# A change to a kernel

A Trainium2 kernel in Tile for eight cores. Each change is traced through the code before it is run; then its result is given, and at the end why.

## The inputs

From the reference program:

~~~python
kernel_name = 'mk_adj_resnorm_d2_adj_512_10e2f9'
_drawn_inputs = setup_float32
def setup_float32(seed: int = 0):
    np.random.seed(seed)
    _w = jnp.asarray
    def _rec_inputs():
        import jax
        import jax.numpy as jnp
        _gk = jax.random.key(0)
        x = -0.0005207 + 1.001 * jax.random.normal(jax.random.fold_in(_gk, 1), (16, 1024, 512), jnp.float32)
        _w = (1.0 + jnp.arange(1024, dtype=jnp.float32)) ** -0.5
        _w = _w / _w.mean()
        _pij = jnp.clip(0.015625 * _w[:, None] * _w[None, :], 0.0, 1.0)
        _a = jax.random.uniform(jax.random.fold_in(_gk, 2), (16, 1024, 1024)) < _pij
        _a = jnp.logical_or(_a, jnp.eye(1024, dtype=bool))
        _af = _a.astype(jnp.float32)
        adj = _af
        return x, adj
    x, adj = _rec_inputs()
    def _L0_gnn_setup():
        import jax, jax.numpy as jnp
        import numpy as np
        N = 4096
        F_IN = 512
        UNITS = 64
        HEADS = 8
        NEG_BIG = -10000000000.0
        key = jax.random.key(0)
        ks = jax.random.split(key, 7)
        X = jax.random.normal(ks[0], (1, N, F_IN), dtype=jnp.float32)
        A = (jax.random.uniform(ks[1], (1, N, N)) < 0.008).astype(jnp.float32)
        A = jnp.maximum(A, jnp.eye(N, dtype=jnp.float32)[None])
        glorot = lambda k, shp: jax.random.uniform(k, shp, jnp.float32, -1.0, 1.0) * jnp.sqrt(6.0 / (shp[-2] + shp[-1]))
        W = glorot(ks[2], (HEADS, F_IN, UNITS))
        b = jnp.zeros((HEADS, UNITS), dtype=jnp.float32)
        a_self = glorot(ks[3], (HEADS, UNITS, 1))[..., 0]
        a_neigh = glorot(ks[4], (HEADS, UNITS, 1))[..., 0]
        return {'X': X, 'A': A, 'W': W, 'b': b, 'a_self': a_self, 'a_neigh': a_neigh}
    _L0_gnn_all = _L0_gnn_setup()
    _L0_gnn_in = {k: v for k, v in _L0_gnn_all.items() if k in ('W', 'b', 'a_self', 'a_neigh', )}
    del _L0_gnn_all
    def _L1_gnn_setup():
        import jax, jax.numpy as jnp
        import numpy as np
        EPS = 1e-06
        key = jax.random.key(0)
        k1, k2, k3 = jax.random.split(key, 3)
        B, N, F, O = (8, 4096, 512, 512)
        x = jax.random.normal(k1, (B, N, F), dtype=jnp.float32)
        adj = jax.random.uniform(k2, (B, N, N), dtype=jnp.float32)
        W = jax.random.normal(k3, (O, 2 * F), dtype=jnp.float32) * (1.0 / np.sqrt(2 * F))
        return {'x': x, 'adj': adj, 'W': W}
    _L1_gnn_all = _L1_gnn_setup()
    _L1_gnn_in = {k: v for k, v in _L1_gnn_all.items() if k in ('W', )}
    del _L1_gnn_all
    return {
        "x": x,
        "adj": adj,
        "L0_gnn_W": _L0_gnn_in["W"],
        "L0_gnn_b": _L0_gnn_in["b"],
        "L0_gnn_a_self": _L0_gnn_in["a_self"],
        "L0_gnn_a_neigh": _L0_gnn_in["a_neigh"],
        "L1_gnn_W": _L1_gnn_in["W"],
    }
def setup_float32(seed=0):
    import zlib
    import numpy as np
    out = dict(_drawn_inputs(seed))
    spreads = {'L0_gnn_b': (0.0, 0.1)}
    factors = {}
    for name, (base, spread) in spreads.items():
        noise = np.random.default_rng([zlib.crc32(name.encode()), seed]).standard_normal(out[name].shape)
        drawn = base * np.exp(spread * noise) if base else spread * noise
        out[name] = jnp.asarray(drawn.astype(out[name].dtype))
    for name, factor in factors.items():
        out[name] = (out[name] * factor).astype(out[name].dtype)
    return out
def setup_inputs():
    return {k: jnp.asarray(v).astype(jnp.bfloat16) for k, v in setup_float32(0).items()}
~~~

## The kernel

This version passes the check below.

~~~python
from concourse import mybir, bass
from concourse.libnrt import PhysicalAddress, get_dma_mask_from_physical, logical_to_physical_core_id
from concourse.masks import make_identity
bf16 = mybir.dt.bfloat16
f32 = mybir.dt.float32
ALU = mybir.AluOpType
AF = mybir.ActivationFunctionType
ENG = mybir.EngineType
N, F, H, U = 1024, 512, 8, 64
NT, KT = N // 128, F // 128
NG = 2
TYPES = {0: "DPDPDPDP", 1: "DMDMDMDM"}
BOUND = 50.0
def heads_of(g, kinds):
    return [h for h in range(H) if TYPES[g][h] in kinds]
def merge(main, side, start=0.0, end=1.0):
    n, m = len(main), len(side)
    k = 0
    for i, c in enumerate(main):
        c()
        due = m if end <= start else int(m * min(1.0, max(0.0, ((i + 1) / n - start) / (end - start))) + 1e-9)
        while k < due:
            side[k]()
            k += 1
    while k < m:
        side[k]()
        k += 1
def input_shard_spec():
    c = ("core_a", "core_b", "hbm")
    return {"x": (c, None, None), "adj": (c, None, None)}
def order_after(tc, later, earlier):
    tc.add_manual_dep(later.ins, earlier.ins.name,
                      mybir.DependencyInfo(mybir.DependencyClass.NoSync, mybir.DependencyReason.DATA),
                      reason="first matmul of the bank clears it")
def kernel(tc, ins, outs):
    nc = tc.nc
    x_d, adj_d, out = ins["x"], ins["adj"], outs[0]
    W0_d, b_d, as_d, an_d, W1_d = (ins["L0_gnn_W"], ins["L0_gnn_b"], ins["L0_gnn_a_self"], ins["L0_gnn_a_neigh"],
                                   ins["L1_gnn_W"])
    V, S, G, T_ = nc.vector, nc.scalar, nc.gpsimd, nc.tensor
    recv = nc.dram_tensor("recv", [7, NG * NT, 128, F], bf16)
    r_dram = nc.dram_tensor("r_rows", [NG, H, N], bf16)
    n_dram = nc.dram_tensor("n_rows", [NG, H, N], f32)
    with (
        tc.sbuf_pool(name="const", bufs=1) as cp,
        tc.sbuf_pool(name="big", bufs=1) as bp,
        tc.sbuf_pool(name="work", bufs=2) as wp,
        tc.sbuf_pool(name="small", bufs=4) as sp,
        tc.psum_pool(name="pg", bufs=4) as pg,
        tc.psum_pool(name="po", bufs=4) as po,
    ):
        ident = cp.tile([128, 128], bf16, name="ident")
        make_identity(nc, ident[:])
        ones = cp.tile([128, 128], bf16, name="ones")
        G.memset(ones[:], 1.0)
        eps_t = cp.tile([128, 1], f32, name="eps")
        G.memset(eps_t[:], 1e-5)
        brow = cp.tile([1, H * U], bf16, name="brow")
        a_s = cp.tile([128, 4], bf16, name="a_s")
        a_n = cp.tile([128, 4], bf16, name="a_n")
        ablk = cp.tile([128, 72], bf16, name="ablk")
        W0 = cp.tile([128, KT, H, U], bf16, name="W0")
        x_t = [bp.tile([128, NT, F], bf16, name="x%d" % g) for g in range(NG)]
        def load_x(g, eng):
            for q in range(2):
                eng.dma_start(out=x_t[g][:, 4 * q:4 * q + 4, :],
                              in_=x_d[g, 512 * q:512 * q + 512, :].rearrange("(t p) f -> p t f", p=128))
        a_nat = {}
        def load_a(g, eng):
            for ib in range(NT):
                a_nat[g, ib] = wp.tile([128, N], bf16, name="anat", bufs=10)
                eng.dma_start(out=a_nat[g, ib][:], in_=adj_d[g, ib * 128:ib * 128 + 128, :])
        for kt in range(KT):
            nc.scalar.dma_start(out=W0[:, kt, :, :],
                                in_=W0_d[:, kt * 128:kt * 128 + 128, :].rearrange("h p u -> p h u"))
        nc.gpsimd.dma_start(out=a_s[:], in_=as_d[:, :].rearrange("(a b) u -> (b u) a", b=2))
        nc.gpsimd.dma_start(out=a_n[:], in_=an_d[:, :].rearrange("(a b) u -> (b u) a", b=2))
        nc.gpsimd.dma_start(out=brow[:], in_=b_d[:, :].rearrange("(o h) u -> o (h u)", o=1))
        load_x(0, nc.sync)
        load_x(1, nc.sync)
        load_a(0, nc.sync)
        W1n = [wp.tile([128, 2, 2 * F], bf16, name="TD", bufs=4) for _ in range(2)]
        for q in range(2):
            nc.sync.dma_start(out=W1n[q][:],
                              in_=W1_d[256 * q:256 * q + 256, :].rearrange("(t p) f -> p t f", p=128))
        G.memset(ablk[:], 0.0)
        for b in range(2):
            G.tensor_copy(out=ablk[64 * b:64 * b + 64, b:b + 55:18], in_=a_s[64 * b:64 * b + 64, :])
            G.tensor_copy(out=ablk[64 * b:64 * b + 64, 8 + b:8 + b + 55:18], in_=a_n[64 * b:64 * b + 64, :])
        Wa = cp.tile([128, KT, 16], bf16, name="Wa")
        Wl = cp.tile([128, KT, 16], bf16, name="Wl")
        def make_wa():
            W0T = wp.tile([128, 4, F], bf16, name="TD", bufs=4)
            for hp in range(4):
                ps = pg.tile([128, F], bf16, name="g")
                for kt in range(KT):
                    T_.transpose(ps[:, kt * 128:kt * 128 + 128], W0[:, kt, 2 * hp:2 * hp + 2, :], ident[:])
                (S.copy if hp % 2 else V.tensor_copy)(out=W0T[:, hp, :], in_=ps[:])
            ps = pg.tile([128, KT, 16], f32, name="g")
            first = None
            for kt in range(KT):
                for hp in range(4):
                    mm = T_.matmul(ps[:, kt, :], lhsT=W0T[:, hp, kt * 128:kt * 128 + 128],
                                   rhs=ablk[:, 16 * hp:16 * hp + 16], start=first is None, stop=kt == 3 and hp == 3)
                    if first is not None:
                        order_after(tc, mm, first)
                    first = mm
            V.tensor_copy(out=Wa[:], in_=ps[:])
            V.tensor_tensor(out=Wl[:], in0=ps[:], in1=Wa[:], op=ALU.subtract)
        xT, w_, nw_, v1_, v_, r_, AT, fv, fb, R_ = {}, {}, {}, {}, {}, {}, {}, {}, {}, {}
        top = cp.tile([128, NG], f32, name="top")
        def x_transpose(g):
            xT[g] = bp.tile([128, KT, N], bf16, name="xT", bufs=2)
            for q in range(4):
                ps = pg.tile([128, KT, 256], bf16, name="g")
                for it in range(2):
                    for kt in range(KT):
                        T_.transpose(ps[:, kt, it * 128:it * 128 + 128],
                                     x_t[g][:, 2 * q + it, kt * 128:kt * 128 + 128], ident[:])
                (S.copy if q % 2 else V.tensor_copy)(out=xT[g][:, :, 256 * q:256 * q + 256], in_=ps[:])
        def scalars(g):
            ps = pg.tile([128, NT, 16], f32, name="g")
            prev = None
            for it in range(NT):
                for kt in range(KT):
                    mm = T_.matmul(ps[:, it, :], lhsT=xT[g][:, kt, it * 128:it * 128 + 128], rhs=Wa[:, kt, :],
                                   start=prev is None, stop=it == NT - 1 and kt == KT - 1)
                    if prev is not None:
                        order_after(tc, mm, prev)
                    prev = mm
            V.tensor_reduce(out=top[:, g:g + 1], in_=ps[:], axis=mybir.AxisListType.XY, op=ALU.max,
                            apply_absolute_value=True)
            sc = cp.tile([128, NT, 16], f32, name="sc%d" % g)
            V.tensor_scalar(out=sc[:], in0=ps[:], scalar1=BOUND, scalar2=-BOUND, op0=ALU.min, op1=ALU.max)
            r_[g] = cp.tile([128, NT, H], bf16, name="r%d" % g)
            w_[g] = cp.tile([128, NT, H], f32, name="w%d" % g)
            v1_[g] = cp.tile([128, NT, H], f32, name="v1%d" % g)
            v_[g] = cp.tile([128, NT, H], f32, name="v%d" % g)
            nw_[g] = cp.tile([128, NT, H], f32, name="nw%d" % g)
            S.activation(out=r_[g][:], in_=sc[:, :, 0:8], func=AF.Exp, scale=-0.8)
            S.activation(out=w_[g][:], in_=sc[:, :, 8:16], func=AF.Exp, scale=0.8)
            S.activation(out=v1_[g][:], in_=sc[:, :, 8:16], func=AF.Exp, scale=0.2)
            V.tensor_tensor(out=v_[g][:], in0=w_[g][:], in1=v1_[g][:], op=ALU.mult)
            V.tensor_scalar(out=nw_[g][:], in0=w_[g][:], scalar1=-1.0, scalar2=None, op0=ALU.mult)
            rr = wp.tile([H, N], bf16, name="rr", bufs=1)
            ps = pg.tile([H, N], bf16, name="g")
            for it in range(NT):
                T_.transpose(ps[:, it * 128:it * 128 + 128], r_[g][:, it, :], ident[:])
            S.copy(out=rr[:], in_=ps[:])
            nc.gpsimd.dma_start(out=r_dram[g], in_=rr[:])
        def load_r(g):
            for h in range(H):
                if TYPES[g][h] != "P":
                    R_[g, h] = wp.tile([128, N], bf16, name="R", bufs=6)
                    nc.gpsimd.dma_start(out=R_[g, h][:], in_=r_dram[g, h:h + 1, :].broadcast_to([128, N]))
        def exact_attention(g):
            sn = cp.tile([128, NT, 16], f32, name="sn")
            fh = cp.tile([128, NT, U], bf16, name="fh")
            with tc.For_i(0, NT, 1) as it:
                ps = pg.tile([128, 16], f32, name="g")
                for kt in range(KT):
                    for Wp in (Wa, Wl):
                        T_.matmul(ps[:], lhsT=xT[g][:, kt, bass.ds(it * 128, 128)], rhs=Wp[:, kt, :],
                                  start=kt == 0 and Wp is Wa, stop=kt == KT - 1 and Wp is Wl)
                V.tensor_copy(out=sn[:, bass.ds(it, 1), :], in_=ps[:].unsqueeze(1))
            for h in range(H):
                nc.sync.dma_start(out=n_dram[g, h].rearrange("(t p) -> p t", p=128), in_=sn[:, :, 8 + h])
            with tc.For_i(0, H, 1) as h:
                with tc.For_i(0, NT, 1) as jt:
                    ps = pg.tile([128, U], f32, name="g")
                    T_.matmul(ps[:], lhsT=ones[0:1, :], rhs=brow[:, bass.ds(h * U, U)], start=True, stop=False)
                    for kt in range(KT):
                        T_.matmul(ps[:], lhsT=xT[g][:, kt, bass.ds(jt * 128, 128)], rhs=W0[:, kt, bass.ds(h, 1), :],
                                  start=False, stop=kt == KT - 1)
                    V.tensor_copy(out=fh[:, bass.ds(jt, 1), :], in_=ps[:].unsqueeze(1))
                nb = wp.tile([128, N], f32, name="TP", bufs=4)
                nc.sync.dma_start(out=nb[:], in_=n_dram[g, bass.ds(h, 1), :].broadcast_to([128, N]))
                with tc.For_i(0, NT, 1) as it:
                    am = wp.tile([128, N], bf16, name="TP", bufs=4)
                    nc.sync.dma_start(out=am[:], in_=adj_d[g, bass.ds(it * 128, 128), :])
                    e = wp.tile([128, N], f32, name="TP", bufs=4)
                    mk = wp.tile([128, N], f32, name="TP", bufs=4)
                    p = wp.tile([128, N], bf16, name="diag")
                    pT = wp.tile([128, NT, 128], bf16, name="diag")
                    one = sp.tile([128, 4], f32, name="one")
                    V.tensor_copy(out=one[:, 0:1].unsqueeze(2), in_=sn[:, bass.ds(it, 1), bass.ds(h, 1)])
                    S.activation(out=e[:], in_=nb[:], func=AF.Identity, bias=one[:, 0:1])
                    V.scalar_tensor_tensor(out=e[:], in0=e[:], scalar=0.2, in1=e[:], op0=ALU.mult, op1=ALU.max)
                    V.tensor_scalar(out=mk[:], in0=am[:], scalar1=1e10, scalar2=-1e10, op0=ALU.mult, op1=ALU.add)
                    V.tensor_tensor(out=e[:], in0=e[:], in1=mk[:], op=ALU.add)
                    V.tensor_reduce(out=one[:, 1:2], in_=e[:], axis=mybir.AxisListType.X, op=ALU.max, negate=True)
                    S.activation(out=p[:], in_=e[:], func=AF.Exp, bias=one[:, 1:2], accum_out=one[:, 2:3])
                    V.reciprocal(out=one[:, 3:4], in_=one[:, 2:3])
                    ps = pg.tile([128, NT, 128], bf16, name="g")
                    for jt in range(NT):
                        T_.transpose(ps[:, jt, :], p[:, jt * 128:jt * 128 + 128], ident[:])
                    V.tensor_copy(out=pT[:], in_=ps[:])
                    ps = pg.tile([128, U], f32, name="g")
                    for jt in range(NT):
                        T_.matmul(ps[:], lhsT=pT[:, jt, :], rhs=fh[:, jt, :], start=jt == 0, stop=jt == NT - 1)
                    hb = sp.tile([128, 1, U], bf16, name="hx")
                    V.tensor_scalar(out=hb[:, 0, :], in0=ps[:], scalar1=one[:, 3:4], scalar2=0.0, op0=ALU.mult,
                                    op1=ALU.max)
                    xs = x_t[g][:, bass.ds(it, 1), bass.ds(h * U, U)]
                    V.tensor_tensor(out=xs, in0=xs, in1=hb[:], op=ALU.add)
        cnt = cp.tile([1, 1], mybir.dt.int32, name="cnt")
        def count_bad():
            bad = cp.tile([128, NG], bf16, name="bad")
            V.tensor_scalar(out=bad[:], in0=top[:], scalar1=BOUND, scalar2=None, op0=ALU.is_gt)
            ps = pg.tile([1, NG], f32, name="g")
            T_.matmul(ps[:], lhsT=ones[:, 0:1], rhs=bad[:], start=True, stop=True)
            tot = cp.tile([1, 1], f32, name="tot")
            V.tensor_reduce(out=tot[:], in_=ps[:], axis=mybir.AxisListType.X, op=ALU.add)
            V.tensor_copy(out=cnt[:], in_=tot[:])
        def guard():
            val = nc.values_load(cnt[0:1, 0:1], min_val=0, max_val=128 * NG)
            with tc.If(val > 0):
                for g in range(NG):
                    exact_attention(g)
                for g in range(NG):
                    V.memset(xT[g][:], 0.0)
                V.memset(brow[:], 0.0)
                V.memset(fv[0][:, :, :, 0:U], 0.0)
                V.memset(fb[0][:, :, :, 0:U], 0.0)
        def at_chunks(g):
            AT[g] = bp.tile([128, NT, N], bf16, name="AT%d" % g)
            def tr(ib):
                ps = pg.tile([128, NT, 128], bf16, name="g")
                for jt in range(NT):
                    T_.transpose(ps[:, jt, :], a_nat[g, ib][:, jt * 128:jt * 128 + 128], ident[:])
                (V.tensor_copy if g == 0 and ib % 2 else S.copy)(out=AT[g][:, :, ib * 128:ib * 128 + 128], in_=ps[:])
            return [lambda ib=ib: tr(ib) for ib in range(NT)]
        def feat_chunks(g):
            fv[g] = bp.tile([128, NT, H, U + 1], bf16, name="fv", bufs=2)
            fb[g] = bp.tile([128, NT, 4, U + 2], bf16, name="fb", bufs=2)
            G.memset(fb[g][:, :, :, U + 1:U + 2], 1.0)
            def one(jt):
                V.tensor_copy(out=fv[g][:, jt, :, U:U + 1], in_=v1_[g][:, jt, :].unsqueeze(2))
                V.tensor_copy(out=fb[g][:, jt, :, U:U + 1], in_=v_[g][:, jt, 1:8:2].unsqueeze(2))
                ps = pg.tile([128, H, U], f32, name="g")
                T_.matmul(ps[:], lhsT=ones[0:1, :], rhs=brow[:], start=True, stop=False)
                for kt in range(KT):
                    T_.matmul(ps[:], lhsT=xT[g][:, kt, jt * 128:jt * 128 + 128], rhs=W0[:, kt, :, :], start=False,
                              stop=kt == KT - 1)
                V.tensor_tensor(out=fv[g][:, jt, :, 0:U], in0=ps[:],
                                in1=v1_[g][:, jt, :].unsqueeze(2).broadcast_to([128, H, U]), op=ALU.mult)
                V.tensor_tensor(out=fb[g][:, jt, :, 0:U], in0=ps[:, 1:8:2, :],
                                in1=v_[g][:, jt, 1:8:2].unsqueeze(2).broadcast_to([128, 4, U]), op=ALU.mult)
            return [lambda jt=jt: one(jt) for jt in range(NT)]
        rdeg, deg, uT = {}, {}, {}
        def head_chunks(g, h):
            kind = TYPES[g][h]
            k = h // 2
            cols = U + 2 if h == 1 else U + 1
            st = {}
            def acc(it, lhsT, rhs, stop):
                b = it // 4
                mm = T_.matmul(st["O"][b][:, it % 4, 0:rhs.shape[-1]], lhsT=lhsT, rhs=rhs, start=b not in st,
                               stop=stop and it % 4 == 3)
                if b in st:
                    order_after(tc, mm, st[b])
                st[b] = mm
            def part(q):
                if q == 0 and kind == "P":
                    st["dg"] = wp.tile([128, NT, 128], bf16, name="diag")
                    for ib in range(NT):
                        V.tensor_scalar(out=st["dg"][:, ib, :], in0=ident[:], scalar1=r_[g][:, ib, h:h + 1],
                                        scalar2=None, op0=ALU.mult)
                if q == 0:
                    st["O"] = [po.tile([128, 4, U + 2], f32, name="O") for _ in range(2)]
                Tt = wp.tile([128, 2, N], bf16, name="TD" if kind == "D" else "TP", bufs=4)
                for e in range(2):
                    jt = 2 * q + e
                    if kind == "P":
                        for hf in range(2):
                            M = pg.tile([128, 512], f32, name="g")
                            for ib in range(4):
                                T_.matmul(M[:, ib * 128:ib * 128 + 128],
                                          lhsT=a_nat[g, 4 * hf + ib][:, jt * 128:jt * 128 + 128],
                                          rhs=st["dg"][:, 4 * hf + ib, :], start=ib == 0, stop=ib == 3)
                            S.activation(out=Tt[:, e, 512 * hf:512 * hf + 512], in_=M[:], func=AF.Relu,
                                         bias=nw_[g][:, jt, h:h + 1])
                    elif kind == "M":
                        S.activation(out=Tt[:, e, :], in_=R_[g, h][:], func=AF.Relu, bias=nw_[g][:, jt, h:h + 1])
                    else:
                        V.tensor_scalar(out=Tt[:, e, :], in0=R_[g, h][:], scalar1=w_[g][:, jt, h:h + 1],
                                        scalar2=None, op0=ALU.max)
                if kind != "P":
                    V.tensor_tensor(out=Tt[:], in0=Tt[:], in1=AT[g][:, 2 * q:2 * q + 2, :], op=ALU.mult)
                for e in range(2):
                    jt = 2 * q + e
                    for it in range(NT):
                        sl = slice(it * 128, it * 128 + 128)
                        if kind != "D":
                            acc(it, AT[g][:, jt, sl], fb[g][:, jt, k, 0:cols], False)
                        acc(it, Tt[:, e, sl], fv[g][:, jt, h, :], jt == NT - 1)
                if q == 3:
                    O = st["O"]
                    rec = sp.tile([128, NT], f32, name="rec")
                    hb = sp.tile([128, NT, U], bf16, name="hb")
                    for b in range(2):
                        bs = slice(4 * b, 4 * b + 4)
                        V.reciprocal(out=rec[:, bs].unsqueeze(2), in_=O[b][:, :, 64:65])
                        V.scalar_tensor_tensor(out=hb[:, bs, :], in0=O[b][:, :, 0:64], scalar=0.0,
                                               in1=rec[:, bs].unsqueeze(2).broadcast_to([128, 4, U]),
                                               op0=ALU.max, op1=ALU.mult)
                        xs = x_t[g][:, bs, h * U:h * U + U]
                        V.tensor_tensor(out=xs, in0=xs, in1=hb[:, bs, :], op=ALU.add)
                    if h == 1:
                        deg[g] = cp.tile([128, NT], f32, name="deg%d" % g)
                        rdeg[g] = cp.tile([128, NT], f32, name="rdeg%d" % g)
                        for b in range(2):
                            V.tensor_scalar(out=deg[g][:, 4 * b:4 * b + 4].unsqueeze(2), in0=O[b][:, :, 65:66],
                                            scalar1=1e-6, scalar2=None, op0=ALU.max)
                        V.reciprocal(out=rdeg[g][:], in_=deg[g][:])
            return [lambda q=q: part(q) for q in range(4)]
        def u_transpose(g, kt):
            if kt == 0:
                uT[g] = bp.tile([128, KT, N], bf16, name="xT", bufs=2)
            ps = pg.tile([128, N], bf16, name="g")
            for it in range(NT):
                T_.transpose(ps[:, it * 128:it * 128 + 128], x_t[g][:, it, kt * 128:kt * 128 + 128], ident[:])
            S.copy(out=uT[g][:, kt, :], in_=ps[:])
        def att_chunks(g):
            chunks = []
            for kt in range(KT):
                two = [head_chunks(g, h) for h in (2 * kt, 2 * kt + 1)]
                for q in range(4):
                    for c in two:
                        chunks.append(c[q])
                chunks.append(lambda kt=kt: u_transpose(g, kt))
            return chunks
        W1T = cp.tile([128, 8, F], bf16, name="W1T")
        def prep_w1():
            sums = cp.tile([128, 8], f32, name="w1s")
            junk = sp.tile([128, F], bf16, name="tt", bufs=3)
            for q in range(2):
                for t in range(2):
                    for hf in range(2):
                        c = 4 * q + 2 * t + hf
                        S.activation(out=junk[:], in_=W1n[q][:, t, hf * F:hf * F + F], func=AF.Copy,
                                     accum_out=sums[:, c:c + 1])
            V.tensor_scalar(out=sums[:], in0=sums[:], scalar1=1.0 / F, scalar2=None, op0=ALU.mult)
            for q in range(2):
                for t in range(2):
                    for hf in range(2):
                        c = 4 * q + 2 * t + hf
                        wsl = W1n[q][:, t, hf * F:hf * F + F]
                        V.tensor_scalar(out=wsl, in0=wsl, scalar1=sums[:, c:c + 1], scalar2=None, op0=ALU.subtract)
            for kt in range(8):
                ps = pg.tile([128, F], bf16, name="g")
                for ob in range(4):
                    T_.transpose(ps[:, ob * 128:ob * 128 + 128], W1n[ob // 2][:, ob % 2, kt * 128:kt * 128 + 128], ident[:])
                S.copy(out=W1T[:, kt, :], in_=ps[:])
        def layer1_chunks(g, ot):
            st = {"t1": {}}
            def stats(b):
                if b == 0:
                    st["mv"] = sp.tile([128, NT, 2], f32, name="mv0", bufs=1)
                    for n in ("rs", "sd", "dr", "q", "e1"):
                        st[n] = sp.tile([128, NT], f32, name=n + "0", bufs=1)
                mv = st["mv"]
                bs = slice(4 * b, 4 * b + 4)
                for it in range(4 * b, 4 * b + 4):
                    bt = sp.tile([128, 6], f32, name="st")
                    V.bn_stats(out=bt[:], in_=x_t[g][:, it, :])
                    V.bn_aggr(out=mv[:, it, :], in_=bt[:])
                sd, rs, dr, q, e1 = (st[n][:, bs] for n in ("sd", "rs", "dr", "q", "e1"))
                S.activation(out=sd.unsqueeze(2), in_=mv[:, bs, 1:2], func=AF.Sqrt, bias=eps_t[:])
                V.reciprocal(out=rs, in_=sd)
                V.tensor_tensor(out=dr, in0=deg[g][:, bs], in1=rs, op=ALU.mult)
                V.tensor_tensor(out=q, in0=rdeg[g][:, bs], in1=sd, op=ALU.mult)
                V.tensor_scalar(out=e1.unsqueeze(2), in0=mv[:, bs, 1:2], scalar1=1e-5, scalar2=1e-5, op0=ALU.add,
                                op1=ALU.mult)
                if b == 1:
                    st["y"] = bp.tile([128, NT, F], bf16, name="fv", bufs=2)
            def proj(t, off):
                ps = pg.tile([128, F], f32, name="g")
                for kt in range(KT):
                    T_.matmul(ps[:], lhsT=uT[g][:, kt, t * 128:t * 128 + 128], rhs=W1T[:, off + kt, :],
                              start=kt == 0, stop=kt == KT - 1)
                return ps
            def ymm(jt):
                S.activation(out=st["y"][:, jt, :], in_=proj(jt, KT)[:], func=AF.Copy, scale=st["rs"][:, jt:jt + 1])
            def z1mm(it):
                st["t1"][it] = sp.tile([128, F], bf16, name="t1", bufs=4)
                S.activation(out=st["t1"][it][:], in_=proj(it, 0)[:], func=AF.Copy, scale=st["dr"][:, it:it + 1])
            def zmm(it):
                sl = slice(it * 128, it * 128 + 128)
                ps = pg.tile([128, F], f32, name="g")
                T_.matmul(ps[:], lhsT=ident[:], rhs=st["t1"][it][:], start=True, stop=False)
                for jt in range(NT):
                    T_.matmul(ps[:], lhsT=AT[g][:, jt, sl], rhs=st["y"][:, jt, :], start=False, stop=jt == NT - 1)
                tt = sp.tile([128, F], bf16, name="tt", bufs=3)
                S.activation(out=tt[:], in_=ps[:], func=AF.Relu, scale=st["q"][:, it:it + 1])
                V.tensor_tensor(out=tt[:], in0=tt[:], in1=x_t[g][:, it, :], op=ALU.add)
                bt = sp.tile([128, 6], f32, name="st")
                mv = sp.tile([128, 2], f32, name="mv1")
                V.bn_stats(out=bt[:], in_=tt[:])
                V.bn_aggr(out=mv[:], in_=bt[:])
                rs = sp.tile([128, 1], f32, name="rs1")
                S.activation(out=rs[:], in_=mv[:, 1:2], func=AF.Sqrt, bias=st["e1"][:, it:it + 1])
                V.reciprocal(out=rs[:], in_=rs[:])
                V.tensor_scalar(out=ot[it][:, :], in0=tt[:], scalar1=mv[:, 0:1], scalar2=rs[:], op0=ALU.subtract,
                                op1=ALU.mult)
            z1 = [lambda t=t: z1mm(t) for t in range(NT)]
            z2 = [lambda t=t: zmm(t) for t in range(NT)]
            mixed = z1[:4] + [c for t in range(4) for c in (z2[t], z1[t + 4])] + z2[4:]
            return [lambda: stats(0), lambda: stats(1)] + [lambda t=t: ymm(t) for t in range(NT)] + mixed
        ot = {0: [wp.tile([128, F], bf16, name="ot%d" % i, bufs=1) for i in range(NT)]}
        at0 = at_chunks(0)
        with tc.manual_schedule(engines={ENG.PE, ENG.Activation, ENG.DVE}):
            warm = wp.tile([128, F], bf16, name="rr", bufs=1)
            V.memset(warm[:], 0.0)
            ps = pg.tile([128, F], f32, name="g")
            for _ in range(9):
                T_.matmul(ps[:], lhsT=warm[:, 0:128], rhs=warm[:], start=True, stop=True)
            x_transpose(0)
            make_wa()
            scalars(0)
            f0 = feat_chunks(0)
            for c in f0[:4]:
                c()
            x_transpose(1)
            scalars(1)
            f0[4]()
            count_bad()
            for c in [f0[5]] + at0[:4]:
                c()
        tc.no_sync_barrier()
        guard()
        load_r(0)
        load_a(1, nc.sync)
        load_r(1)
        for c in f0[6:7] + at0[4:6] + f0[7:] + at0[6:]:
            c()
        side = [prep_w1] + at_chunks(1) + feat_chunks(1)
        merge(att_chunks(0), side, 0.05, 0.8)
        merge(att_chunks(1), layer1_chunks(0, ot[0]), 0.0, 0.75)
        ot1 = [wp.tile([128, 4, F], bf16, name="TD", bufs=4) for _ in range(2)]
        ot[1] = [ot1[i // 4][:, i % 4, :] for i in range(NT)]
        for c in layer1_chunks(1, ot[1]):
            c()
        send(tc, nc, out, recv, ot)
def send(tc, nc, out, recv, ot):
    npc = NG * NT
    tiles = [ot[g][t] for g in range(NG) for t in range(NT)]
    with tc.collective(replica_groups=[list(range(8))], shared_outs=[recv[:, :, :, :]], sems=npc // 2) as cc:
        for arm in tc.SwitchCoreId([ENG.Pool, ENG.SP], n=256):
            r = arm.logical % 8
            base = arm.logical - r
            me = int(arm) % 128
            dst = logical_to_physical_core_id(base, arm.node_id_4, trn_type="TRN2")
            if r:
                pa = PhysicalAddress.from_phys(dst, node_id=arm.node_id_4)
                mask = get_dma_mask_from_physical(me, dst)
                for i in range(npc):
                    cc.remote_dma(recv[r - 1, i], tiles[i][:, :], remote_sem=cc.sems[i // 2], pid=pa.pnc,
                                  routing_id=pa.rid, dma_engine_mask=mask)
            else:
                cc.wait_entry_barrier(synchronizes=[recv[:, :, :, :]])
                n = 0
                for k in range(1, 8):
                    src = logical_to_physical_core_id(base + k, arm.node_id_4, trn_type="TRN2")
                    n += bin(get_dma_mask_from_physical(src, dst)).count("1")
                for i in range(0, npc, 2):
                    for t in (i, i + 1):
                        nc.sync.dma_start(out=out[t // 8, (t % 8) * 128:(t % 8) * 128 + 128, :], in_=tiles[t][:, :])
                    cc.wait_inc(cc.sems[i // 2], 2 * n, acquire=[recv[:, i:i + 2]])
                    for t in (i, i + 1):
                        nc.sync.dma_start(out=out[2 + t // 8:16:2, (t % 8) * 128:(t % 8) * 128 + 128, :],
                                          in_=recv[:, t])
~~~

## The check

Each version is built for the chip and then run in the instruction-level simulator with its race detector on. The run must end, and the outputs must be finite and agree with the reference within bounds. A version can fail by a data race, a semaphore race, a deadlock, NaN or inf, wrong values, a read of memory that it has not written, or a refusal by the build. The simulator fills memory that was never written with NaN and refuses most reads of bytes that still belong to an earlier tile. Tile gives a tile its slot at its first write; tiles of one tag take their slots in the order in which the code first writes them, while other ready work may be reordered; a deadlock over slots is found when the kernel is built.

## Change 1, to the kernel above

~~~diff
--- before.py
+++ after.py
@@ -71,7 +71,7 @@
                 a_nat[g, ib] = wp.tile([128, N], bf16, name="anat", bufs=10)
                 eng.dma_start(out=a_nat[g, ib][:], in_=adj_d[g, ib * 128:ib * 128 + 128, :])
         for kt in range(KT):
-            nc.scalar.dma_start(out=W0[:, kt, :, :],
+            nc.sync.dma_start(out=W0[:, kt, :, :],
                                 in_=W0_d[:, kt * 128:kt * 128 + 128, :].rearrange("h p u -> p h u"))
         nc.gpsimd.dma_start(out=a_s[:], in_=as_d[:, :].rearrange("(a b) u -> (b u) a", b=2))
         nc.gpsimd.dma_start(out=a_n[:], in_=an_d[:, :].rearrange("(a b) u -> (b u) a", b=2))
@@ -142,6 +142,7 @@
             S.activation(out=v1_[g][:], in_=sc[:, :, 8:16], func=AF.Exp, scale=0.2)
             V.tensor_tensor(out=v_[g][:], in0=w_[g][:], in1=v1_[g][:], op=ALU.mult)
             V.tensor_scalar(out=nw_[g][:], in0=w_[g][:], scalar1=-1.0, scalar2=None, op0=ALU.mult)
+        def r_rows(g):
             rr = wp.tile([H, N], bf16, name="rr", bufs=1)
             ps = pg.tile([H, N], bf16, name="g")
             for it in range(NT):
@@ -413,27 +414,31 @@
             warm = wp.tile([128, F], bf16, name="rr", bufs=1)
             V.memset(warm[:], 0.0)
             ps = pg.tile([128, F], f32, name="g")
-            for _ in range(9):
+            for _ in range(11):
                 T_.matmul(ps[:], lhsT=warm[:, 0:128], rhs=warm[:], start=True, stop=True)
+            make_wa()
             x_transpose(0)
-            make_wa()
             scalars(0)
             f0 = feat_chunks(0)
-            for c in f0[:4]:
-                c()
+            f0[0]()
+            r_rows(0)
+            f0[1]()
             x_transpose(1)
             scalars(1)
-            f0[4]()
+            f0[2]()
+            r_rows(1)
             count_bad()
-            for c in [f0[5]] + at0[:4]:
+            for c in f0[3:4] + at0[:4]:
                 c()
         tc.no_sync_barrier()
         guard()
         load_r(0)
+        with tc.manual_schedule(engines={ENG.PE, ENG.Activation, ENG.DVE}):
+            for c in f0[4:5] + at0[4:6] + f0[5:6] + at0[6:] + f0[6:]:
+                c()
+        tc.no_sync_barrier()
         load_a(1, nc.sync)
         load_r(1)
-        for c in f0[6:7] + at0[4:6] + f0[7:] + at0[6:]:
-            c()
         side = [prep_w1] + at_chunks(1) + feat_chunks(1)
         merge(att_chunks(0), side, 0.05, 0.8)
         merge(att_chunks(1), layer1_chunks(0, ot[0]), 0.0, 0.75)
~~~

### Trace

1. Hunks in order.
 - W0: four DMAs into `W0` move from `nc.scalar` to `nc.sync`; same slices, bf16 to bf16.
 - `scalars`: its tail becomes `r_rows(g)`, touching tag `rr` (bufs=1), one `g` bank, and `r_dram[g]`.
 - First manual block: 11 warm matmuls instead of 9; `make_wa()` before `x_transpose(0)`; `r_rows(0)` and `r_rows(1)` inserted; `f0` now runs chunks 0 to 3 there.
 - After `guard()`: `load_r(0)`, a second manual block with the remaining `f0` and `at0` chunks, a second `tc.no_sync_barrier()`, then `load_a(1)` and `load_r(1)`.

2. W0 queue. The loop stands before `load_x(0, nc.sync)`, so SP issues four W0 loads, then x0, x1, a0 and W1n. The Trainium skill, in its DMA page, says that plain copies belong on SP or ACT, and that issue on one queue does not order completion. Is a reader relying on queue order? The readers are `T_.transpose(ps[...], W0[:, kt, 2 * hp:2 * hp + 2, :], ident[:])` and the matmuls of `feat_chunks`; both name the tile `W0`, so Tile gives each a semaphore wait on its loads. No access relies on the queue.

3. `make_wa` first. It reads `W0`, `ident` and `ablk`. `ablk` is written by `G.memset` and eight `G.tensor_copy` calls placed above it, fed by the `a_s` and `a_n` loads on gpsimd. It reads no `xT`, so the move loses no producer. `W0T` is tag TD with 4 slots: W1n[0], W1n[1], then W0T, which makes 3. The W1n loads wait for no slot, so W0T's first write finds a slot. `Wa` is written before `scalars(0)` reads it as `rhs=Wa[:, kt, :]`. The bank shared by 16 matmuls still has one `start` and an `order_after` chain.

4. Warm matmuls. Eleven times `start=True, stop=True` into one `g` tile that nobody reads. `warm` is fully written by `V.memset(warm[:], 0.0)`. The bank and `warm` are released after the eleventh.

5. Split of `scalars`. New names in `r_rows`: `r_[g]` is the dictionary entry that `scalars(g)` fills with `S.activation(out=r_[g][:], ...)`. `scalars(0)` runs before `r_rows(0)`, with `f0[0]` between; `scalars(1)` precedes `f0[2]` and `r_rows(1)`. `rr` and `ps` are local. `ps` is [8, 1024] bf16, 2048 bytes, one bank; eight transposes of 128 columns each fill it. Both calls are present, so both rows of `r_dram` are written.

6. Tag `rr`, one slot: first writes are warm (DVE memset), rr(0) (ACT copy), rr(1) (ACT copy). Can the fixed ACT order deadlock here? rr(0) waits for the warm matmuls, which come first on PE. rr(1)'s copy waits for the DMA `out=r_dram[0], in_=rr[:]` on gpsimd. That DMA needs only rr(0)'s copy, which is earlier on ACT. Other Pool work ahead of that DMA in the code is identity, memsets, the small loads, the `ablk` copies and the fb memset made by `feat_chunks(0)`; none needs a later ACT instruction. There is no cycle.

7. `g` slots in the first block, four banks. Trip start: warm takes one, then four W0 transposes, the `Wa` bank, four xT banks, the `scalars` bank, `f0[0]`, and the rr bank. Each bank's readers follow its writers in the same chunk: the two `scalars` readers (`tensor_reduce`, `tensor_scalar`) come before the next chunk's DVE work, and the rr bank is drained by `S.copy`. Middle: `x_transpose(1)` four banks, `scalars(1)`, `f0[2]`, rr, count. Last: `f0[3]` and four `at0` banks, drained alternately by ACT and DVE. Every slot wait points to earlier code on every engine, so in-order execution advances.

8. Feature chunk coverage. Calls: `f0[0]`, `f0[1]`, `f0[2]`, `f0[3:4]`, then `f0[4:5]`, `f0[5:6]`, `f0[6:]`. Indices 0 to 7 appear once each. For `at0`: `[:4]`, `[4:6]`, `[6:]`, again 0 to 7 once. So `fv[0]`, `fb[0]` and `AT[0]` are full before `att_chunks(0)`. `f0[0]` reads `v1_[0]` and `v_[0]` from `scalars(0)`, and `brow` from its load.

9. Guard semantics. With two more chunks after `guard()`, is the taken branch still right? It zeroes `xT[g]` and `brow`, and columns 0:U of `fv[0]` and `fb[0]`. Chunks 4 to 7 then compute zero from zero `xT` and zero `brow`, and write zeros into 0:U; chunks 0 to 3 are zeroed by the memsets. Columns U and U+1 (weight and ones) survive, so the denominators stay valid. In the branch not taken, chunks 4 to 7 write real values. `BOUND` is 50; whichever way it goes the result holds. `count_bad` reads both columns of `top`, written by `scalars(0)` and `scalars(1)` before it.

10. `load_r(0)` before the second block. Kinds "DPDPDPDP" give R tiles for heads 0, 2, 4, 6: four of six slots, so no wait. It reads `r_dram[0]`, written by `r_rows(0)`. That DRAM pair is on gpsimd, and the Trainium skill says two DMAs on one queue are not ordered, so a completion wait is needed; `r_dram` is one named tensor in both calls, which is what Tile tracks. `r_dram[1]` has the same shape of dependency. The split changes when the write is issued, not what is named.

11. Second manual block. It needs `xT[0]`, `W0`, `a_nat[0, 4..7]` and `v_`/`v1_` data, all with producers above. Does a producer sit behind the second barrier? Only `load_a(1)` and `load_r(1)` moved behind it, and nothing in the block reads `a_nat[1, ...]` or `R_[1, h]`. Banks: f0[4], at0[4], at0[5], f0[5], at0[6], at0[7], f0[6], f0[7], each drained inside its chunk. `a_nat[0]` holds 8 of 10 slots.

12. After the barrier. `load_a(1)` takes two free slots and its other six wait until `at_chunks(1)` has read earlier tiles of group 1. `at_chunks(1)` in `side` reads those tiles while group 0's later P heads still need `a_nat[0]`: 8 + 2 fills 10 slots. This count looks tight against the code order of `g` tiles. The merge, the head order and `load_a(1)` preceding `att_chunks(0)` are untouched, and this stretch stays outside manual scheduling, where work that is not ready can yield to ready work. The moved `at0` chunks, now earlier, only finish uses of `a_nat[0]` sooner. `load_r(1)` needs four M heads and four D heads, 8 tiles: 2 free now, 6 as heads of both groups retire, on a queue whose order Tile picks.

13. Space. No tile's shape or bufs value changes; `rr` keeps its 2 KiB slot. No growth in SBUF, PSUM or DRAM.

14. Weighing. No fault was found. The riskiest new access is the ACT copy into rr(1) within the fixed order, closed by `nc.gpsimd.dma_start(out=r_dram[g], in_=rr[:])`, which depends only on earlier work. The residual doubt is a slot deadlock around the second manual block and the a_nat wait of step 12. The forecast is that the version passes.

Verdict before the run: it passes the check (chance of passing: 87 in 100).

### Result

The version passed the check.

## Why change 1 passed

A near version deadlocked:

~~~text
concourse.bass_interp.DeadlockException: Deadlock detected!
Tile anat_788 (needed by I-789, InstDMACopy from kernel.py::72) is waiting for a slot of tag 'anat' (without tag= or offset=, a tile's tag is its name) of pool 'work' (bufs=10); all of that tag's slots are held by anat_139, anat_141, anat_143, anat_145, anat_147, anat_149, anat_151, anat_153, anat_784, anat_786.
Tile R_804 (needed by I-805, InstDMACopy from kernel.py::156) is waiting for a slot of tag 'R' (without tag= or offset=, a tile's tag is its name) of pool 'work' (bufs=6); all of that tag's slots are held by R_776, R_778, R_780, R_782, R_800, R_802.
[cut]
~~~

From that version to this one:

~~~diff
--- before.py
+++ after.py
@@ -434,10 +434,10 @@
         guard()
         load_r(0)
-        load_a(1, nc.sync)
-        load_r(1)
         with tc.manual_schedule(engines={ENG.PE, ENG.Activation, ENG.DVE}):
             for c in f0[4:5] + at0[4:6] + f0[5:6] + at0[6:] + f0[6:]:
                 c()
         tc.no_sync_barrier()
+        load_a(1, nc.sync)
+        load_r(1)
         side = [prep_w1] + at_chunks(1) + feat_chunks(1)
         merge(att_chunks(0), side, 0.05, 0.8)
~~~

The place easiest to break is the second `tc.no_sync_barrier()` beside the loads of group 1. Tag `anat` has 10 slots and `a_nat[0]` holds 8, so `load_a(1, nc.sync)` finds 2 free. The other six tiles wait until `at_chunks(1)`, in `side`, has read earlier tiles of group 1; the P heads of group 0 keep `a_nat[0]` until their last reads, `lhsT=a_nat[g, 4 * hf + ib]` in `att_chunks(0)`. Tag `R` has 6 slots; `load_r(0)` takes four, and `load_r(1)` asks for eight.

In this version both loads follow the second barrier, on the same side as the work that releases the slots. The near version issued them before it. Its message fits: `anat_788` waits while eight tiles of the first load plus `anat_784` and `anat_786` hold all ten; `R_804` waits behind `R_776` to `R_782`, `R_800` and `R_802`. Those loads had to be placed before the barrier, and their releasers stood after it.

The deciding rule is that a tile which is first written before the barrier and finds no free slot of its tag must get a slot freed by work which the barrier does not put later. It comes from the code and the message together. The kernel before the change also had `load_a(1, nc.sync)` ahead of the heads; it was protected because no second barrier stood between them.

On a chip. No chip run of this version is shown, and a pass in the simulator leaves that open.

The trace in hindsight. Step 12 decided it: it counts 8 + 2 slots of `anat`, names `at_chunks(1)` as the releaser, and places the loads after the barrier. Step 11 asked only whether a producer lay behind the second barrier; the releasers of slots were the danger, and step 14 named `rr` as the riskiest access, keeping a slot deadlock only as a residual doubt.

Step 3 is false in "eight `G.tensor_copy` calls": the loop `for b in range(2)` makes two each trip, four in all. Step 7's list of banks leaves out that of `f0[1]`, which runs between `r_rows(0)` and `x_transpose(1)`. Step 2's list of readers of `W0` leaves out `exact_attention`.

Step 12's "work that is not ready can yield to ready work" and "a queue whose order Tile picks" are supported only in part: the check lets other ready work be reordered, but keeps the first writes of one tag in code order. The passing build settles the slot doubts of steps 12 and 14. The taken branch of `guard()`, traced in step 9, is not shown to have run.

To carry over. When a change adds a scheduling barrier behind prefetch loads, count the free slots of each load's tag and check that no reader which must release the rest stands behind the barrier.
